# A change to a kernel

A Trainium2 kernel in raw Bass. Each change is traced through the code before it is run; then its result is given, and at the end why.

## The inputs

From the reference program:

~~~python
kernel_name = 'mk_sandwich_d4_jaxref_r8_0198a7'
~~~

The reference program's inputs, by name, type and shape:

~~~text
L0_attn_x: float32 [8, 256, 128]
L0_attn_w_q: float32 [128, 1024]
L0_attn_w_k: float32 [128, 1024]
L0_attn_w_v: float32 [128, 2048]
L0_attn_w_a: float32 [128, 16]
L0_attn_w_b: float32 [128, 16]
L0_attn_w_g: float32 [128, 2048]
L0_attn_w_out: float32 [2048, 128]
L0_attn_A_log: float32 [16]
L0_attn_dt_bias: float32 [16]
L0_attn_conv_q: float32 [1024, 4]
L0_attn_conv_k: float32 [1024, 4]
L0_attn_conv_v: float32 [2048, 4]
L0_attn_norm_w: float32 [128]
L0_ffn_wqkv: float32 [2, 128, 1536]
L0_ffn_q_scale: float32 [2, 64]
L0_ffn_k_scale: float32 [2, 64]
L0_ffn_wo: float32 [2, 512, 128]
L0_ffn_ln_g: float32 [2, 128]
L0_ffn_ln_b: float32 [2, 128]
L0_ffn_w1: float32 [2, 128, 682]
L0_ffn_b1: float32 [2, 682]
L0_ffn_w2: float32 [2, 341, 128]
L0_ffn_b2: float32 [2, 128]
L1_attn_W1_q: float32 [64, 256]
L1_attn_W2_q: float32 [64, 256]
L1_attn_W1_k: float32 [64, 128]
L1_attn_W2_k: float32 [64, 128]
L1_attn_Wv: float32 [128, 128]
L1_attn_bv: float32 [128]
L1_attn_Wo: float32 [128, 128]
L1_attn_bo: float32 [128]
L1_ffn_w1_w: float32 [512, 128]
L1_ffn_w1_s: float32 [512]
L1_ffn_w2_w: float32 [512, 128]
L1_ffn_w2_s: float32 [512]
L1_ffn_h1_w: float32 [512, 512]
L1_ffn_h1_s: float32 [512]
L1_ffn_h2_w: float32 [512, 512]
L1_ffn_h2_s: float32 [512]
L1_ffn_w3_w: float32 [128, 512]
L1_ffn_w3_s: float32 [128]
L2_attn_Wq: float32 [128, 1024]
L2_attn_Wk: float32 [128, 1024]
L2_attn_Wv: float32 [128, 1024]
L2_attn_Wo: float32 [1024, 128]
L2_ffn_gate_W: float32 [128, 8]
L2_ffn_gate_b: float32 [8]
L2_ffn_expert_W: float32 [8, 128, 128]
L2_ffn_expert_b: float32 [8, 128]
L3_attn_ln1_w: float32 [128]
L3_attn_ln1_b: float32 [128]
L3_attn_ln2_w: float32 [128]
L3_attn_ln2_b: float32 [128]
L3_attn_m1_W_in: float32 [512, 128]
L3_attn_m1_conv_w: float32 [256, 4]
L3_attn_m1_conv_b: float32 [256]
L3_attn_m1_W_xp: float32 [136, 256]
L3_attn_m1_W_dt: float32 [256, 8]
L3_attn_m1_dt_b: float32 [256]
L3_attn_m1_A_log: float32 [256, 64]
L3_attn_m1_D: float32 [256]
L3_attn_m1_W_out: float32 [128, 256]
L3_attn_m2_W_in: float32 [512, 128]
L3_attn_m2_conv_w: float32 [256, 4]
L3_attn_m2_conv_b: float32 [256]
L3_attn_m2_W_xp: float32 [136, 256]
L3_attn_m2_W_dt: float32 [256, 8]
L3_attn_m2_dt_b: float32 [256]
L3_attn_m2_A_log: float32 [256, 64]
L3_attn_m2_D: float32 [256]
L3_attn_m2_W_out: float32 [128, 256]
L3_ffn_w_gate: int32 [384, 128]
L3_ffn_w_up: int32 [384, 128]
L3_ffn_w_down: int32 [128, 384]
~~~

## The kernel

This version passes the check below. Parts that the changes do not touch are left out, as marked.

~~~python
from contextlib import ExitStack
import concourse.bass as bass
from concourse import mybir
F32 = mybir.dt.float32
BF16 = mybir.dt.bfloat16
I32 = mybir.dt.int32
ALU = mybir.AluOpType
ACT = mybir.ActivationFunctionType
AXX = mybir.AxisListType.X
P = 128
B, T, D = 8, 256, 128
NT = B * T // P
TPB = T // P
PAD = 4
LNEPS = 1e-5
class Core:
    def __init__(self, nc, dram, ctx):
        self.nc, self.dram, self.parts, self.cleared = nc, dram, 0, []
        sb = lambda name, shape, dt=F32: ctx.enter_context(nc.sbuf_tensor(name, shape, dt))
        self.banks = ctx.enter_context(nc.psum_tensor("banks", [P, 8, 512], F32))
        self.bank = [self.banks[:, i, :] for i in range(8)]
        self.X = sb("residual", [P, NT, D])
        self.Y = sb("block_out", [P, NT, D])
        self.HT = sb("norm_featmajor", [P, B, PAD + T])
        self.H = sb("norm", [P, NT, D])
        self.ident = sb("ident", [P, P])
class Part:
# ... lines 28 to 33 left out
    def sb(self, name, shape, dt=F32):
        return self.ctx.enter_context(self.nc.sbuf_tensor(f"{name}_{self.id}", shape, dt))
    def sem(self, name):
        self.sems.append(self.nc.alloc_semaphore(f"{name}_{self.id}"))
        return self.sems[-1]
# ... lines 39 to 46 left out
def over(ap, n):
    return ap.unsqueeze(len(ap.shape)).to_broadcast([*ap.shape, n])
# ... lines 49 to 53 left out
        loaded = p.sem("loaded")
# ... lines 55 to 72 left out
def layer_norm_steps(nc, dve, src, stats, mv, rstd, var_ready, rstd_ready, r, apply):
    HALF = NT // 2
# ... lines 75 to 88 left out
def normalise(k, add_y=False, make_ht=True, src=None, affine=None, norm=True, meanwhile=None):
# ... lines 90 to 92 left out
    with Part(k) as p:
# ... lines 94 to 97 left out
        H = k.H
        var_ready, rstd_ready = p.sem("var"), p.sem("rstd")
        tile_ready, h_ready, turned = p.sem("tile"), p.sem("h"), p.sem("turned")
# ... lines 101 to 156 left out
def ffn_ternary(k, add_y):
# ... lines 158 to 160 left out
    with Part(k) as p:
# ... lines 162 to 168 left out
        loaded, w3_loaded = p.sem("loaded"), p.sem("w3_loaded")
# ... lines 170 to 180 left out
        with nc.Block() as block:
# ... lines 182 to 207 left out
            def _(act):
                act.wait_ge(loaded, 48)
                with act.Fori(0, NCH) as c:
                    for ob in range(KB):
                        act.wait_ge(pair, c * KB + ob + 1)
                        nc.scalar.activation(gate[:, ob, :], k.bank[ob][:], ACT.Silu,
                                             scale=sc[:, 0, ob:ob + 1]).then_inc(gated, 1)
                    for l in range(2):
                        for ob in range(KB):
                            act.wait_ge(lin[l], c * KB + ob + 1)
                            nc.scalar.activation(hid[l + 1][:, ob, :], k.bank[4 * l + ob][:], ACT.Gelu,
                                                 scale=sc[:, 2 + l, ob:ob + 1]).then_inc(gelu[l], 1)
# ... lines 220 to 244 left out
        loaded, scaled = p.sem("loaded"), p.sem("scaled")
# ... lines 246 to 289 left out
def lay_out_experts(i, d, np):
    E = 8
# ... lines 292 to 297 left out
def ffn_experts(k, add_y):
# ... lines 299 to 301 left out
    with Part(k) as p:
# ... lines 303 to 305 left out
        S, M, W, V = (p.sb(n, [P, NT, E]) for n in ("score", "mask", "weight", "tmp"))
# ... lines 307 to 309 left out
        AT = p.sb("weighted_act", [P, 2, E, D])
# ... lines 311 to 315 left out
        loaded, gates, clipped, exped = p.sem("loaded"), p.sem("gates"), p.sem("clipped"), p.sem("exped")
# ... lines 317 to 320 left out
        turned = k.bank[6][:, P:2 * P]
# ... lines 322 to 324 left out
        def weights(sp):
# ... lines 326 to 328 left out
            sp.dma_start(iota[:], k.dram["iota8"].partition_broadcast(P)).then_inc(loaded, 16)
            sp.dma_start(eb[:], k.dram["l2f_eb"]).then_inc(loaded, 16)
        normalise(k, add_y, meanwhile=weights)
        with nc.Block() as block:
            @block.tensor
            def _(pe):
# ... lines 335 to 353 left out
                nc.tensor.transpose(turned, W[:].rearrange("p t e -> p (t e)"), k.ident[:]).then_inc(w_turned, 1)
# ... lines 355 to 363 left out
            def _(act):
                def weigh(t):
                    n = t // 2
                    if t >= STAGED:
                        act.wait_ge(experts, t + 1)
                    if n > 1:
                        act.wait_ge(added, n - 1)
                    for e in range(E):
                        src = ZS[:, t, e] if t < STAGED else by_expert(pair(t))[:, e]
                        i = nc.scalar.activation(AT[:, n % 2, e], src, ACT.Identity, scale=W[:, t, e:e + 1])
                    i.then_inc(taken_act, 1)
                def bias(n):
                    act.wait_ge(biases, n + 1)
                    nc.scalar.activation(BS[:, FOUR * n:FOUR * (n + 1), :], bias_bank(n).rearrange("p (t d) -> p t d", d=D),
                                         ACT.Copy).then_inc(biased, 1)
                act.wait_ge(experts, 1)
                nc.scalar.activation(ZS[:, 0], by_expert(pair(0)), ACT.Copy).then_inc(staged, 1)
                act.wait_ge(clipped, 1)
                nc.scalar.activation(W[:], S[:], ACT.Exp).then_inc(exped, 1)
                for t in range(1, STAGED):
                    act.wait_ge(experts, t + 1)
                    nc.scalar.activation(ZS[:, t], by_expert(pair(t)), ACT.Copy).then_inc(staged, 1)
                act.wait_ge(w_turned, 1)
                nc.scalar.activation(WT[:], turned, ACT.Copy).then_inc(wt_ready, 1)
# ... lines 388 to 397 left out
            def _(pool):
# ... lines 399 to 403 left out
                def add_up(t):
                    n = t // 2
                    pool.wait_ge(taken_act, n + 1)
                    v.tensor_tensor(HS[:], AT[:, n % 2, 0:4], AT[:, n % 2, 4:8], ALU.add).then_inc(added, 1)
# ... lines 408 to 418 left out
            def _(dve):
# ... lines 420 to 426 left out
                v.tensor_reduce(r[:], S[:], AXX, ALU.max)
                dve.drain()
                v.tensor_tensor(S[:], S[:], over(r[:], E), ALU.subtract).then_inc(clipped, 1)
                v.memset(M[:], 0.0)
                dve.wait_ge(exped, 1)
                v.tensor_reduce(r[:], W[:], AXX, ALU.add)
# ... lines 433 to 435 left out
                v.tensor_tensor(W[:], W[:], over(r[:], E), ALU.mult)
                dve.drain()
                for n in range(TOPK):
                    left = W if n == 0 else S
                    v.tensor_reduce(r[:], left[:], AXX, ALU.max)
                    dve.drain()
                    v.tensor_tensor(V[:], left[:], over(r[:], E), ALU.is_equal)
                    dve.drain()
                    v.scalar_tensor_tensor(out=V[:], in0=V[:], scalar=-100.0, in1=across(iota[:], NT),
                                           op0=ALU.mult, op1=ALU.add)
                    dve.drain()
                    v.tensor_reduce(r[:], V[:], AXX, ALU.min)
                    dve.drain()
                    v.tensor_tensor(V[:], V[:], over(r[:], E), ALU.is_equal)
                    dve.drain()
                    v.tensor_add(M[:], M[:], V[:])
                    if n < TOPK - 1:
                        v.scalar_tensor_tensor(out=S[:], in0=V[:], scalar=-2.0, in1=left[:], op0=ALU.mult, op1=ALU.add)
# ... lines 454 to 456 left out
                v.tensor_reduce(r[:], W[:], AXX, ALU.add)
# ... lines 458 to 460 left out
                v.scalar_tensor_tensor(out=W[:], in0=W[:], scalar=1.0 / TOPK, in1=over(r[:], E),
# ... lines 462 to 464 left out
                def weigh(t):
                    n = t // 2
                    if t < STAGED:
                        dve.wait_ge(staged, t + 1)
                        v.tensor_tensor(DT[:, n % 3], ZS[:, t], over(W[:, t, :], D), ALU.mult)
                    else:
                        dve.wait_ge(experts, t + 1)
                        v.tensor_tensor(DT[:, n % 3], by_expert(pair(t)), over(W[:, t, :], D),
                                        ALU.mult).then_inc(taken_dve, 1)
                def add_up(t):
                    n = t // 2
                    v.tensor_reduce(k.Y[:, t], DT[:, n % 3].rearrange("p e d -> p d e"), AXX, ALU.add).then_inc(summed, 1)
                weigh(0)
                for t in range(2, NT, 2):
                    weigh(t)
                    dve.drain()
                    add_up(t - 2)
                dve.drain()
                add_up(NT - 2)
def lay_out_flash(i, d, np):
    for n in "qkv":
        d[f"l2a_w{n}"] = i[f"L2_attn_W{n}"]
    d["l2a_wo"] = by_blocks(i["L2_attn_Wo"])
    d["l2a_forget"] = np.tile(np.array([-3e38, 0, 0, 0], np.float32), 4)
    d["l2a_keep"] = np.tile(np.array([0, 1, 1, 1], np.float32), 4)
def flash_attn(k, add_y):
    nc, H, DK, NJ = k.nc, 16, 64, 4
# ... lines 492 to 523 stand in the diff
            with eng.Fori(1, B // 2 - 1) as i:
                batch(2 * i, 0, 2 * i + 1, 2 * i - 1)
# ... lines 526 to 740 stand in the diff
                                  i["L1_attn_Wv"].T], 1)
    d["l1a_wprev"] = np.concatenate([wq[0][D:], wq[1][D:]], 1)
    d["l1a_wo"] = i["L1_attn_Wo"].T
    d["l1a_bias"] = np.stack([i["L1_attn_bv"], i["L1_attn_bo"]])
    d["causal"] = np.triu(np.ones((P, P), np.float32))
def plucker_attn(k, add_y):
    nc, H, LC = k.nc, 16, 6
    DH, SLOT = D // H, 32
    G = H // 4
    PAIRS = [(0, slice(1, 4), slice(0, 3)), (1, slice(2, 4), slice(3, 5)), (2, slice(3, 4), slice(5, 6))]
    JSIGN = [1.0, -1.0, 1.0, 1.0, -1.0, 1.0]
    with Part(k) as p:
        wx, wprev, wo = p.sb("wx", [P, 4 * 64 + D]), p.sb("wprev", [P, 2 * 64]), p.sb("wo", [P, D])
        bias = p.sb("bias", [P, 2, D])
        causal = p.sb("causal", [P, P])
        xb = p.sb("x_batch", [P, 1 + T])
        pts = p.sb("points", [P, TPB, 2, 2, H, 4])
        HALF, STEP = H // 2, P + DH
        v = p.sb("v_spread", [P, TPB * H * P + P // 2])
        v_of = lambda kt, h: v[:, (kt * H + h) * P:(kt * H + h + 1) * P]
        diagonal = lambda kt, a: v[:, (kt * H + a * HALF) * P:(kt * H + a * HALF) * P + HALF * STEP].rearrange(
            "p (h x) -> p h x", x=STEP)
        ln, ln2 = p.sb("lines", [P, TPB * 2, H, LC]), p.sb("lines2", [P, TPB * 2, H, LC])
        nrm, half = p.sb("norms", [P, TPB * 2, H]), p.sb("minus_half", [P, TPB * 2, H])
        qk = p.sb("lines_padded", [P, 2, TPB, H, SLOT])
        qkT = p.sb("lines_featmajor", [P, 2, G, T])
        E = p.sb("probs", [P, 2, 4, T + P])
        rsum = p.sb("rsum", [P // 2, 2, T])
        OT = p.sb("heads_out_featmajor", [P, T])
        loaded, xb_ready, proj = p.sem("loaded"), p.sem("xb_ready"), p.sem("proj")
        sq_ready, norm_ready, lines_ready = p.sem("sq_ready"), p.sem("norm_ready"), p.sem("lines_ready")
        turned, t_act, t_dve = p.sem("turned"), p.sem("t_act"), p.sem("t_dve")
        scores, exped, masked, heads = p.sem("scores"), p.sem("exped"), p.sem("masked"), p.sem("heads")
        ot_ready, final, done = (p.sem(n) for n in ("ot_ready", "final", "done"))
        zeroed, v_ready = p.sem("zeroed"), p.sem("v_ready")
        out_bank = lambda a: k.bank[6 + a][:, 0:T]
        def weights(sp):
            sp.dma_start(wx[:], k.dram["l1a_wx"]).then_inc(loaded, 16)
            sp.dma_start(wprev[:], k.dram["l1a_wprev"]).then_inc(loaded, 16)
            sp.dma_start(wo[:], k.dram["l1a_wo"]).then_inc(loaded, 16)
            sp.dma_start(bias[:], k.dram["l1a_bias"].partition_broadcast(P)).then_inc(loaded, 16)
            sp.dma_start(causal[:], k.dram["causal"]).then_inc(loaded, 16)
        normalise(k, add_y, meanwhile=weights)
        with nc.Block() as block:
            @block.tensor
            def _(pe):
                pe.wait_ge(loaded, 80)
                def out_of(pe, b, g):
                    s, a = g % 2, g // 2
                    pe.wait_ge(masked, b * G + g + 1)
                    if g == 0 and not (isinstance(b, int) and b == 0):
                        pe.wait_ge(ot_ready, 2 * b)
                    if g == 2 and not (isinstance(b, int) and b == 0):
# ... lines 794 to 799 left out
                    i.then_inc(heads, 1)
                def project(pe, b):
                    pe.wait_ge(xb_ready, b + 1)
                    for t in range(TPB):
                        o = k.bank[4 + t]
                        nc.tensor.matmul(o[:, 0:384], xb[:, 1 + t * P:1 + (t + 1) * P], wx[:], start=True, stop=False)
                        i = nc.tensor.matmul(o[:, 0:128], xb[:, t * P:(t + 1) * P], wprev[:], start=False, stop=True)
                    i.then_inc(proj, 1)
                def turn_lines(b):
                    pe.wait_ge(lines_ready, b + 1)
                    for n in range(4):
# ... lines 811 to 814 left out
                        i.then_inc(turned, 1)
                def score(b, g):
                    if g > 0:
                        pe.wait_ge(exped, b * G + g)
# ... lines 819 to 827 left out
                    i.then_inc(scores, 1)
                def last_projection(b):
                    pe.wait_ge(ot_ready, 2 * b + 2)
                    for t in range(TPB):
                        i = nc.tensor.matmul(k.bank[7][:, 256 + t * D:256 + (t + 1) * D], OT[:, t * P:(t + 1) * P], wo[:],
                                             start=True, stop=True)
                    i.then_inc(final, 1)
                def batch(b, behind, before):
                    turn_lines(b)
                    if behind is not None:
                        pe.wait_ge(v_ready, b + 1)
                        project(pe, behind)
                    if before is not None:
                        last_projection(before)
                    score(b, 0)
                    for g in range(1, G):
                        score(b, g)
                        out_of(pe, b, g - 1)
                    out_of(pe, b, G - 1)
# ... lines 847 to 853 left out
            def _(act):
                with act.Fori(0, B) as b:
                    for n in (0, 2):
                        act.wait_ge(turned, b * 4 + n + 1)
                        nc.scalar.activation(qkT[:, n // 2, :, 0:P], k.bank[n].rearrange("p (g t) -> p g t", g=G),
                                             ACT.Copy).then_inc(t_act, 1)
                    for g in range(G):
                        s = g % 2
                        act.wait_ge(scores, b * G + g + 1)
                        if g > 1:
                            act.wait_ge(heads, b * G + g - 1)
                        nc.scalar.activation(E[:, s], k.banks[:, 0:4, 0:T + P], ACT.Exp, scale=LC ** -0.5).then_inc(exped, 1)
# ... lines 866 to 881 left out
            def _(dve):
# ... lines 883 to 885 left out
                def load_x(b):
                    vv.tensor_copy(xb[:], k.HT[:, bass.ds(b, 1), PAD - 1:PAD + T].rearrange("p a t -> p (a t)")).then_inc(xb_ready, 1)
                def points(b):
                    dve.wait_ge(proj, b + 1)
# ... lines 890 to 928 left out
                def mask(b, g):
                    dve.wait_ge(exped, b * G + g + 1)
                    for c in (0, T):
                        at = E[:, g % 2, :, c:c + P]
# ... lines 933 to 944 left out
                def batch(b, behind, before):
# ... lines 946 to 976 left out
def lay_out_window(i, d, np):
# ... lines 978 to 980 left out
    for l in range(2):
        d[f"l0f_wqkv{l}"] = i["L0_ffn_wqkv"][l]
        qk = np.stack([i["L0_ffn_q_scale"][l], i["L0_ffn_k_scale"][l]])
# ... lines 984 to 1017 left out
        mats = p.sb("shift", [P, 2, P])
        loaded, moved = p.sem("loaded"), p.sem("moved")
# ... lines 1020 to 1040 left out
def window_attention_layer(k, l, add_y):
    nc, H, DK, HALF = k.nc, 8, 64, 32
    CB, HG, NU, W0, W1 = H * DK // P, 4, 2, P, 192
    with Part(k) as p:
        wqkv, wo = p.sb("wqkv", [P, 3 * 512]), p.sb("wo", [P, CB, D])
        qks, rot, tab = p.sb("qk_scales", [P, 2, 2, DK]), p.sb("rotary", [P, TPB, 2, 2, DK]), p.sb("table", [P, TPB, 2, 2, DK])
        band = p.sb("band", [P, W0 + W1])
        xb = p.sb("x_batch", [P, T])
        sq = p.sb("squares", [P, TPB, 2, 512])
        ss, half = p.sb("norms", [P, TPB, 2, H]), p.sb("minus_half", [P, TPB * 2 * H])
        qn, qr, qk = (p.sb(n, [P, TPB, 2, H, DK]) for n in ("qk_normed", "qk_turned_part", "qk_rotated"))
# ... lines 1052 to 1054 left out
        S = p.sb("scores", [P, 2, HG, W0 + W1])
        E = p.sb("probs", [P, 2, HG, W0 + T])
        mx, rs = p.sb("rowmax", [P, 2, HG, TPB]), p.sb("rowsum", [P, 2, HG, TPB])
        ET = p.sb("probs_keymajor", [P, NU, HG * 3, P])
        TB = (4, 0)
        O = p.sb("heads_out", [P, TPB, 512])
        OT = p.sb("heads_out_featmajor", [P, CB, T])
# ... lines 1062 to 1081 left out
        with nc.Block() as block:
            @block.tensor
            def _(pe):
                pe.wait_ge(q["loaded"], 80)
                def score(b, u):
                    for h in range(HG):
                        hd = HG * u + h
                        rows, c = slice(hd % 2 * DK, (hd % 2 + 1) * DK), hd // 2
                        nc.tensor.matmul(k.bank[h][:, 0:W0], qkT[rows, 0, c, 0:P], qkT[rows, 1, c, 0:P], start=True, stop=True)
                        nc.tensor.matmul(k.bank[h][:, W0:W0 + W1], qkT[rows, 0, c, P:T], qkT[rows, 1, c, DK:T],
                                         start=True, stop=True).then_inc(q["scores"], 1)
                def turn(b, u):
                    pe.wait_ge(q["exped"], b * NU + u + 1)
                    for n in range(HG * 3):
                        i = nc.tensor.transpose(k.bank[TB[u] + n // 4][:, n % 4 * P:(n % 4 + 1) * P],
                                                E[:, u, n // 3, n % 3 * P:(n % 3 + 1) * P], k.ident[:])
                        if n % 4 == 3:
                            i.then_inc(q["p_turned"], 1)
# ... lines 1100 to 1109 left out
                def project(b, t):
                    if t == 0:
                        pe.wait_ge(q["xb_ready"], b + 1)
                    else:
                        pe.wait_ge(q["read_out"], b * TPB + t)
                    for n in range(3):
                        i = nc.tensor.matmul(k.bank[4 + n][:], xb[:, t * P:(t + 1) * P], wqkv[:, n * 512:(n + 1) * 512],
                                             start=True, stop=True)
                    i.then_inc(q["proj"], 1)
                def batch(b, behind):
# ... lines 1120 to 1161 left out
            def _(act):
                def read_out(b, t):
                    act.wait_ge(q["proj"], b * TPB + t + 1)
                    nc.scalar.activation(raw[:, t], k.banks[:, 4:7, :], ACT.Copy).then_inc(q["read_out"], 1)
                def batch(b, behind):
# ... lines 1167 to 1225 left out
            def _(dve):
                vv = nc.vector
                dve.sem_inc(q["heads_out"], 1)
# ... lines 1229 to 1231 left out
                def load_x(b):
                    x = lambda lo, at: k.HT[lo:lo + 64, bass.ds(b, 1), at:at + T].rearrange("p a t -> p (a t)")
                    vv.tensor_copy(xb[0:64, :], x(0, PAD))
                    vv.tensor_copy(xb[64:128, :], x(64, PAD - 1))
                    dve.drain()
                    vv.engine_nop().then_inc(q["xb_ready"], 1)
# ... lines 1238 to 1276 left out
                def out(b, u):
                    dve.wait_ge(q["heads"], b * NU + u + 1)
                    vv.reciprocal(rs[:, u], rs[:, u])
                    dve.drain()
                    for t in range(TPB):
                        i = vv.tensor_tensor(O[:, t, u * 256:(u + 1) * 256].rearrange("p (h d) -> p h d", d=DK),
                                             hout[:, t], over(rs[:, u, :, t], DK), ALU.mult)
                    i.then_inc(q["heads_out"], 1)
                def batch(b, behind):
# ... lines 1286 to 1321 left out
        shifted, affine = p.sb("shifted", [P, NT, D]), p.sb("affine", [P, 2, D])
        loaded, pair, gated, prod, down, out = (p.sem(n) for n in ("loaded", "pair", "gated", "prod", "down", "out"))
# ... lines 1324 to 1387 left out
def gated_delta(k, add_y):
    normalise(k, add_y)
    nc, H, DK, DV, HG = k.nc, 16, 64, 128, 4
    NG = H // HG
# ... lines 1392 to 1394 left out
    LAG, DEPTH, RING, BK, BLOCKS = 2, 4, 4, 16, 8
    with Part(k) as p:
        wq, wk, wv = p.sb("wq", [P, KD]), p.sb("wk", [P, KD]), p.sb("wv", [P, VD])
        wg, wout = p.sb("wg", [P, VD]), p.sb("wout", [P, H, D])
        tri, hide, ident = p.sb("tri", [P, 2, P]), p.sb("hide", [P, P], BF16), p.sb("ident_bf16", [P, P], BF16)
# ... lines 1400 to 1404 left out
        qk, v = p.sb("qk", [P, RING, 4, T]), p.sb("v", [P, RING, TPB, HG, DV])
        AT, PT = p.sb("A_turned", [P, RING, TPB, HG, P]), p.sb("QK_turned", [P, RING, TPB, HG, P])
        ktok = p.sb("k_tokens", [P, RING, 2, P])
        xb = p.sb("x_batch", [P, T])
# ... lines 1409 to 1411 left out
        snb, sp, rq2 = (p.sb(n, [P, RING, TPB, HG]) for n in ("minus_beta_k", "beta_k", "q_power"))
        Tm, TT = p.sb("inv", [P, 2, TPB, HG, P]), p.sb("inv_turned", [P, 2, TPB, HG, P])
        step4, step5, step6 = (p.sb(f"steps{l}", [P, TPB, HG, P]) for l in (4, 5, 6))
        N, U = p.sb("blocks", [64, BK, BK]), p.sb("blocks_inv", [64, BK, BK])
        tmp = p.sb("block_products", [64, BK, BK])
        wd, S = p.sb("weighted", [P, HG, DV]), p.sb("state", [P, 2, DV])
# ... lines 1418 to 1425 left out
        blocks = nc.dram_tensor("delta_blocks", (2, BLOCKS, TPB * HG, BK, BK), F32).ap()
# ... lines 1427 to 1495 left out
                def decays(a, c):
                    qa = a[0]
                    wait(pe, "rD", 2 * qa + c + 1)
                    wait(pe, "AP", 2 * qa)
                    mm(k.bank[6 + c], tri[:, 1, :], flat(rD[:, c]), start=True, stop=False)
                    mm(k.bank[6 + c], ident[:], across(hide[:], HG), start=False, stop=True).then_inc(q["Dps"], 1)
# ... lines 1502 to 1874 left out
                def weigh(e):
                    qe, b, hg = e
                    wait(pool, "z", 2 * qe + 1)
                    wait(pool, "Sps", qe)
                    alone()
                    tt(wd[:], v[:, hg, 0], over(col(dlast, e, 0), DV), ALU.mult).then_inc(q["wd"], 1)
# ... lines 1881 to 1923 left out
                def load_x(a):
                    qa, b, hg = a
                    wait(dve, "gps", 2 * (qa - LAG))
                    dve.sem_inc(q["through_dve"], 1)
                    vv.tensor_copy(xb[:], k.HT[:, bass.ds(b, 1), PAD:].rearrange("p a t -> p (a t)")).then_inc(q["xb"], 1)
# ... lines 1929 to 1992 left out
                    vv.tensor_scalar(sp[:, hg], snb[:, hg], -1.0, None, ALU.mult).then_inc(q["sp"], 1)
# ... lines 1994 to 2086 left out
    nc, H, TH = k.nc, 16, NT * 16
    wab, al = p.sb("wab", [P, 2 * H]), p.sb("alog_dtbias", [P, 2, H])
# ... lines 2089 to 2159 left out
                v.tensor_copy(m["ident"][:], k.ident[:])
# ... lines 2161 to 2163 left out
def lay_out_mamba(i, d, np):
    E, N, R = 2 * D, 64, D // 16
# ... lines 2166 to 2174 left out
        bm, cm = xp[R:R + N], xp[R + N:]
# ... lines 2176 to 2185 left out
        loaded = own.sem("loaded")
# ... lines 2187 to 2226 left out
SN, SE = 64, 2
# ... lines 2228 to 2255 left out
        r1 = p.sb("rest", [P, SCH])
# ... lines 2257 to 2390 left out
def mamba_scan(k, m, mem):
# ... lines 2392 to 2394 left out
    with Part(k) as p:
# ... lines 2396 to 2405 left out
        CBANK, BBANK, ABANK, LEAD, AHEAD = 2, 3, 4, 4, 2
# ... lines 2407 to 2451 left out
                def step(c, n, s):
                    if ahead(c, n, LEAD):
                        b_row(*ahead(c, n, LEAD))
                    if ahead(c, n, 1):
                        c_row(*ahead(c, n, 1))
                    if isinstance(n, int) and n == 0:
                        open_sums(c)
                    add_up(c, n, s % 2)
                    if isinstance(n, int) and n == SN - 1:
                        close_sums(c)
# ... lines 2462 to 2487 left out
                def step(c, n, s):
                    if ahead(c, n, AHEAD):
                        decay(*ahead(c, n, AHEAD), (s + AHEAD) % NS)
                    copy_c(c, n, s)
                    if ahead(c, n, LEAD):
                        copy_b(*ahead(c, n, LEAD), s)
# ... lines 2494 to 2521 left out
                def step(c, n, s):
                    if ahead(c, n, AHEAD):
                        times_b(*ahead(c, n, AHEAD), s + AHEAD)
                    times_c(c, n, s)
# ... lines 2526 to 2554 left out
                def step(c, n, s):
                    if ahead(c, n, 1):
                        scan(*ahead(c, n, 1), (s + 1) % NS)
                    if c and isinstance(n, int) and n == 0:
                        gate(c - 1)
                    times_c(c, n, s)
# ... lines 2561 to 2596 left out
def blocks():
    return [gated_delta, window_attn, plucker_attn, ffn_ternary, flash_attn, ffn_experts, bi_mamba, ffn_int8]
def build_program(nc, dram, todo=None):
# ... lines 2600 to 2634 left out
    dram = {n: nc.dram_tensor(f"in_{n}", a.shape, mybir.dt.from_np(a.dtype), kind="ExternalInput").ap()
            for n, a in arrays.items()}
# ... lines 2637 to 2640 left out
~~~

## The check

Each version is built for the chip and then run in the instruction-level simulator with its race detector on. The run must end, and the outputs must be finite and agree with the reference within bounds. A version can fail by a data race, a semaphore race, a deadlock, NaN or inf, wrong values, a read of memory that it has not written, or a refusal by the build. The simulator fills memory that was never written with NaN and refuses most reads of bytes that still belong to an earlier tile.

## Change 1, to the kernel above

~~~diff
--- before.py
+++ after.py
@@ -492,32 +492,33 @@
     C = H * DK
     CB = C // P
     HG = 4
-    units = [(g, t) for g in range(H // HG) for t in range(TPB)]
-    NU = len(units)
+    NP = H // HG
     with Part(k) as p:
         w = {n: p.sb("w" + n, [P, C]) for n in "qkv"}
         wo = p.sb("wo", [P, CB, D])
-        forget = p.sb("forget", [P, 16])
-        xb = p.sb("x_batch", [P, T])
+        forget = p.sb("forget", [P, 32])
+        xb = p.sb("x_batch", [P, 2, T])
         qk2 = p.sb("qk_featmajor", [P, 2, 2, CB, T])
         v2 = p.sb("v", [P, 2, TPB, C])
-        S = p.sb("probs", [P, 2, HG, T])
+        S = p.sb("probs", [P, 2, 2, HG, T])
         SW = p.sb("weighted", [P, 2, HG, T])
         PT = p.sb("weighted_keymajor", [P, 2, HG * TPB, P])
-        OT = p.sb("heads_out_featmajor", [P, CB, T])
-        bm, m, al, ls, rs, f = (p.sb(n, [P, 2, 16]) for n in ("bm", "m", "alpha", "l", "rowsum", "f"))
+        OT = p.sb("heads_out_featmajor", [P, 2, CB, T])
+        bm, m, al, ls, rs, f = (p.sb(n, [P, 2, 32]) for n in ("bm", "m", "alpha", "l", "rowsum", "f"))
         later = lambda x, s: x[:, s, :].rearrange("p (h j) -> p h j", j=NJ)[:, :, 1:]
         sooner = lambda x, s: x[:, s, :].rearrange("p (h j) -> p h j", j=NJ)[:, :, 0:NJ - 1]
         loaded, xb_ready = p.sem("loaded"), p.sem("xb_ready")
         proj, projected = p.sem("proj"), p.sem("projected")
-        scores, shifted, exped = p.sem("scores"), p.sem("shifted"), p.sem("exped")
+        scores, shifted, exped, alphas = p.sem("scores"), p.sem("shifted"), p.sem("exped"), p.sem("alphas")
         w_ready, weighted, turned, pt_ready = p.sem("w_ready"), p.sem("weighted"), p.sem("turned"), p.sem("pt_ready")
         heads, heads_out = p.sem("heads"), p.sem("heads_out")
         final = p.sem("final")
         qk_flat = [qk2[:, n].rearrange("p a c t -> p (a c t)") for n in range(2)]
         v_flat = [v2[:, n].rearrange("p a c -> p (a c)") for n in range(2)]
         dest = lambda slot, n: (qk_flat if n < 8 else v_flat)[slot][:, n % 8 * 512:(n % 8 + 1) * 512]
-        FILLS = ((0, 1), (2, 3), (4, 5), (6, 7), (8,), (9,), (10,), (11,))
+        scores_of = lambda u: k.banks[:, 2 * u:2 * u + 2, :].rearrange("p b (a t) -> p (b a) t", t=T // NJ)
+        blocks = lambda x: x.rearrange("p h (j t) -> p (h j) t", j=NJ)
+        FIRST = (0, 4, 1, 5, 2, 6, 3, 7, 8, 10, 9, 11)
         def batches(eng, batch):
             batch(0, 0, 1, None)
             batch(1, 1, 2, 0)
@@ -526,215 +527,240 @@
                 batch(2 * i + 1, 1, 2 * i + 2, 2 * i)
             batch(B - 2, 0, B - 1, B - 3)
             batch(B - 1, 1, None, B - 2)
+        def of_pair(op, b, slot, before, j, stage, *rest):
+            if j >= stage:
+                if b is not None:
+                    op(b, slot, j - stage, *rest)
+            elif before is not None:
+                op(before, 1 - slot, j - stage + NP, *rest)
         def weights(sp):
             for n in "qkv":
                 sp.dma_start(w[n][:], k.dram[f"l2a_w{n}"]).then_inc(loaded, 16)
-            sp.dma_start(forget[:], k.dram["l2a_forget"].partition_broadcast(P)).then_inc(loaded, 16)
+            for n in range(2):
+                sp.dma_start(forget[:, 16 * n:16 * n + 16], k.dram["l2a_forget"].partition_broadcast(P)).then_inc(loaded, 16)
             sp.dma_start(wo[:], k.dram["l2a_wo"]).then_inc(loaded, 16)
         normalise(k, add_y, meanwhile=weights)
         with nc.Block() as block:
             @block.tensor
             def _(pe):
-                pe.wait_ge(loaded, 80)
-                def project(b, slot, n):
-                    if n == 0:
+                pe.wait_ge(loaded, 96)
+                def project(b, slot, n, i, o):
+                    if i == 0:
                         pe.wait_ge(xb_ready, b + 1)
-                    if n > 0 or not isinstance(b, int) or b > 0:
-                        pe.wait_ge(projected, b * 12 + n)
-                    o = k.bank[7]
                     if n < 8:
                         for h in range(2):
                             c = n % 4 * 2 + h
-                            i = nc.tensor.matmul(o[:, h * T:(h + 1) * T], w["qk"[n // 4]][:, c * P:(c + 1) * P], xb[:],
-                                                 start=True, stop=True)
+                            mm = nc.tensor.matmul(o[:, h * T:(h + 1) * T], w["qk"[n // 4]][:, c * P:(c + 1) * P], xb[:, slot],
+                                                  start=True, stop=True)
                     else:
                         t, h = (n - 8) // 2, (n - 8) % 2
-                        i = nc.tensor.matmul(o, xb[:, t * P:(t + 1) * P], w["v"][:, h * 512:(h + 1) * 512],
-                                             start=True, stop=True)
-                    i.then_inc(proj, 1)
-                def score(b, slot, u):
-                    g, t = units[u]
-                    s = u % 2
-                    if u == 0:
+                        mm = nc.tensor.matmul(o, xb[:, slot, t * P:(t + 1) * P], w["v"][:, h * 512:(h + 1) * 512],
+                                              start=True, stop=True)
+                    mm.then_inc(proj, 1)
+                def fill(behind, slot, n):
+                    if behind is not None:
+                        pe.wait_ge(projected, behind * 12 + n)
+                        project(behind, 1 - slot, n, n, k.bank[7])
+                def score(b, slot, j, u):
+                    if j == 0 and not (isinstance(b, int) and b == 0):
                         pe.wait_ge(projected, b * 12 + 8)
-                    pe.wait_ge(shifted, b * NU + u + 1)
+                    if not (isinstance(b, int) and b == 0 and j == 0):
+                        pe.wait_ge(shifted, (b * NP + j - 1) * 2 + u + 1)
                     for h in range(HG):
-                        c, r = (g * HG + h) // 2, (g * HG + h) % 2 * DK
-                        i = nc.tensor.matmul(k.bank[2 * s + h % 2][:, h // 2 * T:(h // 2 + 1) * T],
-                                             qk2[r:r + DK, slot, 0, c, t * P:(t + 1) * P], qk2[r:r + DK, slot, 1, c, :],
-                                             start=True, stop=True)
-                    i.then_inc(scores, 1)
-                def turn(b, u):
-                    s = u % 2
-                    pe.wait_ge(weighted, b * NU + u + 3)
-                    pe.wait_ge(pt_ready, b * NU + u + 1)
+                        c, r = (j * HG + h) // 2, h % 2 * DK
+                        mm = nc.tensor.matmul(k.bank[2 * u + h % 2][:, h // 2 * T:(h // 2 + 1) * T],
+                                              qk2[r:r + DK, slot, 0, c, u * P:(u + 1) * P], qk2[r:r + DK, slot, 1, c, :],
+                                              start=True, stop=True)
+                    mm.then_inc(scores, 1)
+                def turn(b, slot, j, u):
+                    n = (b * NP + j) * 2 + u
+                    pe.wait_ge(weighted, n + 1)
+                    if not (isinstance(n, int) and n == 0):
+                        pe.wait_ge(pt_ready, n)
                     for h in range(HG):
                         for kt in range(TPB):
-                            n = h * TPB + kt
-                            i = nc.tensor.transpose(k.bank[4 + n // 4][:, n % 4 * P:(n % 4 + 1) * P],
-                                                    SW[:, s, h, kt * P:(kt + 1) * P], k.ident[:])
-                    i.then_inc(turned, 1)
-                def values(b, slot, u):
-                    g, t = units[u]
-                    s = u % 2
-                    pe.wait_ge(pt_ready, b * NU + u + 2)
-                    pe.wait_ge(heads_out, b * NU + u + 1)
-                    if u == 0:
-                        pe.wait_ge(projected, b * 12 + 12)
+                            at = h * TPB + kt
+                            mm = nc.tensor.transpose(k.bank[4 + at // 4][:, at % 4 * P:(at % 4 + 1) * P],
+                                                     SW[:, u, h, kt * P:(kt + 1) * P], k.ident[:])
+                    mm.then_inc(turned, 1)
+                def last_projection(slot, parts):
+                    for n in parts:
+                        t, c = n // CB, n % CB
+                        mm = nc.tensor.matmul(k.bank[6][:, 256 + t * D:256 + (t + 1) * D], OT[:, slot, c, t * P:(t + 1) * P],
+                                              wo[:, c, :], start=c == 0, stop=c == CB - 1)
+                    return mm
+                def values(b, slot, j, u):
+                    n = (b * NP + j) * 2 + u
+                    pe.wait_ge(pt_ready, n + 1)
+                    if not (isinstance(n, int) and n == 0):
+                        pe.wait_ge(heads_out, n)
                     for h in range(HG):
-                        hd = g * HG + h
+                        hd = j * HG + h
                         at = h % 2 * 2 + h // 2
                         for kt in range(TPB):
-                            i = nc.tensor.matmul(k.bank[6][h % 2 * DK:(h % 2 + 1) * DK, h // 2 * P:(h // 2 + 1) * P],
-                                                 v2[:, slot, kt, hd * DK:(hd + 1) * DK], PT[:, s, at * TPB + kt, :],
-                                                 start=kt == 0, stop=kt == TPB - 1)
-                    i.then_inc(heads, 1)
-                def last_projection(b):
-                    pe.wait_ge(heads_out, b * NU + NU + 1)
-                    for t in range(TPB):
-                        for c in range(CB):
-                            i = nc.tensor.matmul(k.bank[6][:, 256 + t * D:256 + (t + 1) * D], OT[:, c, t * P:(t + 1) * P],
-                                                 wo[:, c, :], start=c == 0, stop=c == CB - 1)
-                    i.then_inc(final, 1)
+                            mm = nc.tensor.matmul(k.bank[6][h % 2 * DK:(h % 2 + 1) * DK, h // 2 * P:(h // 2 + 1) * P],
+                                                  v2[:, slot, kt, hd * DK:(hd + 1) * DK], PT[:, u, at * TPB + kt, :],
+                                                  start=kt == 0, stop=kt == TPB - 1)
+                    if u == 1 and j % 2 == 0 and not (isinstance(b, int) and b == 0):
+                        mm = last_projection(1 - slot, range(4 * j, 4 * j + 8))
+                    mm.then_inc(heads, 1)
+                def step(b, slot, behind, before, j):
+                    fill(behind, slot, 3 * j)
+                    of_pair(turn, b, slot, before, j, 3, 1)
+                    if not (isinstance(b, int) and b == 0 and j == 0):
+                        of_pair(score, b, slot, before, j, 0, 0)
+                    of_pair(values, b, slot, before, j, 3, 0)
+                    fill(behind, slot, 3 * j + 1)
+                    if not (isinstance(b, int) and b == 0 and j == 0):
+                        of_pair(score, b, slot, before, j, 0, 1)
+                    of_pair(turn, b, slot, before, j, 2, 0)
+                    fill(behind, slot, 3 * j + 2)
+                    of_pair(values, b, slot, before, j, 3, 1)
                 def batch(b, slot, behind, before):
-                    more = behind is not None
-                    for u in range(NU):
-                        if more:
-                            project(behind, 1 - slot, FILLS[u][0])
-                        if u + 2 < NU:
-                            score(b, slot, u + 2)
-                        elif more:
-                            score(behind, 1 - slot, u + 2 - NU)
-                        if more and len(FILLS[u]) > 1:
-                            project(behind, 1 - slot, FILLS[u][1])
-                        turn(b, u)
-                        if u > 0:
-                            values(b, slot, u - 1)
-                        elif before is not None:
-                            values(before, 1 - slot, NU - 1)
-                        if u == 1 and before is not None:
-                            last_projection(before)
-                for n in range(12):
-                    project(0, 0, n)
-                score(0, 0, 0)
-                score(0, 0, 1)
+                    for j in range(NP):
+                        step(b, slot, behind, before, j)
+                for i, n in enumerate(FIRST):
+                    if i >= 4:
+                        pe.wait_ge(projected, i - 3)
+                    project(0, 0, n, i, k.bank[4 + i % 4])
+                    if i == 3:
+                        pe.wait_ge(projected, 2)
+                        score(0, 0, 0, 0)
+                        score(0, 0, 0, 1)
+                pe.wait_ge(projected, 12)
                 batches(pe, batch)
-                values(B - 1, 1, NU - 1)
-                last_projection(B - 1)
+                for j in range(3):
+                    step(None, 0, None, B - 1, j)
+                pe.wait_ge(heads_out, B * NP * 2)
+                last_projection(1, range(2 * CB)).then_inc(final, 1)
             @block.scalar
             def _(act):
-                act.sem_inc(pt_ready, 1)
-                act.sem_inc(heads_out, 1)
-                def read_out(b, slot, n):
-                    act.wait_ge(proj, b * 12 + n + 1)
-                    nc.scalar.activation(dest(slot, n), k.bank[7], ACT.Copy).then_inc(projected, 1)
-                def evacuate(b, u):
-                    s = u % 2
-                    act.wait_ge(turned, b * NU + u + 3)
-                    for h in range(2):
-                        i = nc.scalar.activation(PT[:, s, 4 * h:4 * h + 4, :],
-                                                 k.bank[4 + h][:].rearrange("p (a q) -> p a q", q=P), ACT.Copy)
-                    i.then_inc(pt_ready, 1)
-                def out(b, u):
-                    g, t = units[u]
-                    act.wait_ge(heads, b * NU + u + 1)
-                    nc.scalar.activation(OT[:, 2 * g:2 * g + 2, t * P:(t + 1) * P],
+                def read_out(b, slot, n, i, o):
+                    act.wait_ge(proj, b * 12 + i + 1)
+                    nc.scalar.activation(dest(slot, n), o, ACT.Copy).then_inc(projected, 1)
+                def drained(behind, slot, n):
+                    if behind is not None:
+                        read_out(behind, 1 - slot, n, n, k.bank[7])
+                def load_x(b, slot):
+                    nc.scalar.activation(xb[:, slot], k.HT[:, bass.ds(b, 1), PAD:PAD + T].rearrange("p a t -> p (a t)"),
+                                         ACT.Copy).then_inc(xb_ready, 1)
+                def decays(b, slot, j):
+                    act.wait_ge(shifted, (b * NP + j) * 2 + 1)
+                    nc.scalar.activation(later(al, j % 2), later(al, j % 2), ACT.Exp, scale=DK ** -0.5).then_inc(alphas, 1)
+                def exps(b, slot, j, u):
+                    act.wait_ge(shifted, (b * NP + j) * 2 + u + 1)
+                    nc.scalar.activation(S[:, j % 2, u], S[:, j % 2, u], ACT.Exp, scale=DK ** -0.5).then_inc(exped, 1)
+                def evacuate(b, slot, j, u, h):
+                    if h == 0:
+                        act.wait_ge(turned, (b * NP + j) * 2 + u + 1)
+                    i = nc.scalar.activation(PT[:, u, 4 * h:4 * h + 4, :],
+                                             k.bank[4 + h][:].rearrange("p (a q) -> p a q", q=P), ACT.Copy)
+                    if h == 1:
+                        i.then_inc(pt_ready, 1)
+                def out(b, slot, j, u):
+                    act.wait_ge(heads, (b * NP + j) * 2 + u + 1)
+                    if j == 2 and u == 1 and not (isinstance(b, int) and b == 0):
+                        out_block(b - 1)
+                    nc.scalar.activation(OT[:, slot, 2 * j:2 * j + 2, u * P:(u + 1) * P],
                                          k.bank[6][:, 0:2 * P].rearrange("p (c t) -> p c t", t=P), ACT.Copy).then_inc(heads_out, 1)
                 def out_block(b):
-                    act.wait_ge(final, b + 1)
                     nc.scalar.activation(k.Y[:, bass.ds(b * TPB, TPB), :],
                                          k.bank[6][:, 256:].rearrange("p (t d) -> p t d", d=D), ACT.Copy)
+                def step(b, slot, behind, before, j):
+                    drained(behind, slot, 3 * j)
+                    of_pair(evacuate, b, slot, before, j, 3, 1, 0)
+                    of_pair(exps, b, slot, before, j, 1, 1)
+                    of_pair(evacuate, b, slot, before, j, 3, 1, 1)
+                    of_pair(out, b, slot, before, j, 3, 0)
+                    drained(behind, slot, 3 * j + 1)
+                    of_pair(evacuate, b, slot, before, j, 2, 0, 0)
+                    of_pair(decays, b, slot, before, j, 1)
+                    of_pair(evacuate, b, slot, before, j, 2, 0, 1)
+                    drained(behind, slot, 3 * j + 2)
+                    of_pair(exps, b, slot, before, j, 0, 0)
+                    of_pair(out, b, slot, before, j, 3, 1)
                 def batch(b, slot, behind, before):
-                    for u in range(NU):
-                        s = u % 2
-                        act.wait_ge(shifted, b * NU + u + 3)
-                        nc.scalar.activation(later(al, s), later(al, s), ACT.Exp, scale=DK ** -0.5)
-                        nc.scalar.activation(S[:, s], S[:, s], ACT.Exp, scale=DK ** -0.5).then_inc(exped, 1)
-                        if u > 0:
-                            evacuate(b, u - 1)
-                        elif before is not None:
-                            evacuate(before, NU - 1)
-                        if behind is not None:
-                            for n in FILLS[u]:
-                                read_out(behind, 1 - slot, n)
-                        if u == 2 and before is not None:
-                            out_block(before)
-                        if u > 1:
-                            out(b, u - 2)
-                        elif before is not None:
-                            out(before, NU - 2 + u)
-                for n in range(12):
-                    read_out(0, 0, n)
+                    for j in range(NP):
+                        if j == 1 and behind is not None and not (isinstance(behind, int) and behind == B - 1):
+                            load_x(behind + 1, slot)
+                        step(b, slot, behind, before, j)
+                load_x(0, 0)
+                load_x(1, 1)
+                for i, n in enumerate(FIRST):
+                    read_out(0, 0, n, i, k.bank[4 + i % 4])
                 batches(act, batch)
-                evacuate(B - 1, NU - 1)
-                out(B - 1, NU - 2)
-                out(B - 1, NU - 1)
+                for j in range(3):
+                    step(None, 0, None, B - 1, j)
+                act.wait_ge(final, 1)
                 out_block(B - 1)
             @block.gpsimd
             def _(pool):
-                pool.sem_inc(weighted, 2)
-                with pool.Fori(0, B) as b:
-                    for u in range(NU):
-                        s = u % 2
-                        pool.wait_ge(w_ready, b * NU + u + 1)
-                        pool.wait_ge(turned, b * NU + u + 1)
-                        nc.gpsimd.tensor_tensor(SW[:, s].rearrange("p h (j t) -> p (h j) t", j=NJ),
-                                                S[:, s].rearrange("p h (j t) -> p (h j) t", j=NJ),
-                                                over(f[:, s, :], T // NJ), ALU.mult).then_inc(weighted, 1)
+                def weight(b, j, u):
+                    n = (b * NP + j) * 2 + u
+                    if u == 0:
+                        pool.wait_ge(w_ready, b * NP + j + 1)
+                    if not (isinstance(b, int) and n < 2):
+                        pool.wait_ge(turned, n - 1)
+                    nc.gpsimd.tensor_tensor(blocks(SW[:, u]), blocks(S[:, j % 2, u]),
+                                            over(f[:, j % 2, 16 * u:16 * u + 16], T // NJ), ALU.mult).then_inc(weighted, 1)
+                def batch(b):
+                    for j in range(NP):
+                        weight(b, j, 0)
+                        weight(b, j, 1)
+                batch(0)
+                with pool.Fori(1, B) as b:
+                    batch(b)
             @block.vector
             def _(dve):
                 vv = nc.vector
-                dve.sem_inc(shifted, 2)
-                dve.sem_inc(turned, 2)
-                dve.wait_ge(loaded, 80)
-                def shift(b, u):
-                    s = u % 2
-                    dve.wait_ge(scores, b * NU + u + 1)
-                    for h in range(2):
-                        vv.tensor_reduce(bm[:, s, 8 * h:8 * h + 8], k.bank[2 * s + h][:].rearrange("p (a t) -> p a t", a=8),
-                                         AXX, ALU.max)
+                def maxima(b, slot, j, u):
+                    dve.wait_ge(scores, (b * NP + j) * 2 + u + 1)
+                    vv.tensor_reduce(bm[:, j % 2, 16 * u:16 * u + 16], scores_of(u), AXX, ALU.max)
+                def running_max(b, slot, j):
+                    s = j % 2
                     dve.drain()
                     vv.tensor_tensor_scan(m[:, s, :], forget[:], bm[:, s, :], 0.0, ALU.add, ALU.max)
                     dve.drain()
                     vv.tensor_tensor(later(al, s), sooner(m, s), later(m, s), ALU.subtract)
-                    dve.wait_ge(weighted, b * NU + u + 1)
-                    for h in range(2):
-                        i = vv.tensor_tensor(S[:, s, 2 * h:2 * h + 2, :].rearrange("p h (j t) -> p (h j) t", j=NJ),
-                                             k.bank[2 * s + h][:].rearrange("p (a t) -> p a t", a=8),
-                                             over(m[:, s, 8 * h:8 * h + 8], T // NJ), ALU.subtract)
-                    i.then_inc(shifted, 1)
-                def weigh(b, u):
-                    s = u % 2
-                    dve.wait_ge(exped, b * NU + u + 1)
-                    vv.tensor_reduce(rs[:, s, :], S[:, s].rearrange("p h (j t) -> p (h j) t", j=NJ), AXX, ALU.add)
-                    dve.drain()
+                def shift(b, slot, j, u):
+                    n = (b * NP + j) * 2 + u
+                    if not (isinstance(b, int) and n < 4):
+                        dve.wait_ge(weighted, n - 3)
+                    vv.tensor_tensor(blocks(S[:, j % 2, u]), scores_of(u), over(m[:, j % 2, 16 * u:16 * u + 16], T // NJ),
+                                     ALU.subtract).then_inc(shifted, 1)
+                def row_sums(b, slot, j, u):
+                    dve.wait_ge(exped, (b * NP + j) * 2 + u + 1)
+                    vv.tensor_reduce(rs[:, j % 2, 16 * u:16 * u + 16], blocks(S[:, j % 2, u]), AXX, ALU.add)
+                def factors(b, slot, j):
+                    s = j % 2
+                    dve.wait_ge(alphas, b * NP + j + 1)
                     vv.tensor_tensor_scan(ls[:, s, :], al[:, s, :], rs[:, s, :], 0.0, ALU.mult, ALU.add)
                     dve.drain()
                     vv.reciprocal(f[:, s, :], ls[:, s, :])
                     dve.drain()
                     f4 = f[:, s, :].rearrange("p (h j) -> p h j", j=NJ)
                     vv.tensor_tensor(f4[:, :, 0:3], f4[:, :, 0:3], later(al, s), ALU.mult)
-                    for j in (2, 1, 0):
+                    for n in (2, 1, 0):
                         dve.drain()
-                        i = vv.tensor_tensor(f4[:, :, j], f4[:, :, j], f4[:, :, j + 1], ALU.mult)
+                        i = vv.tensor_tensor(f4[:, :, n], f4[:, :, n], f4[:, :, n + 1], ALU.mult)
                     i.then_inc(w_ready, 1)
-                def load_x(b):
-                    vv.tensor_copy(xb[:], k.HT[:, bass.ds(b, 1), PAD:PAD + T].rearrange("p a t -> p (a t)")).then_inc(xb_ready, 1)
+                def step(b, slot, behind, before, j):
+                    of_pair(shift, b, slot, before, j, 1, 1)
+                    of_pair(row_sums, b, slot, before, j, 1, 0)
+                    of_pair(maxima, b, slot, before, j, 0, 0)
+                    of_pair(row_sums, b, slot, before, j, 1, 1)
+                    of_pair(maxima, b, slot, before, j, 0, 1)
+                    of_pair(running_max, b, slot, before, j, 0)
+                    of_pair(shift, b, slot, before, j, 0, 0)
+                    of_pair(factors, b, slot, before, j, 1)
                 def batch(b, slot, behind, before):
-                    if behind is not None:
-                        dve.wait_ge(proj, b * 12 + 12)
-                        load_x(behind)
-                    for u in range(NU):
-                        if u + 1 < NU:
-                            shift(b, u + 1)
-                        elif behind is not None:
-                            shift(behind, 0)
-                        weigh(b, u)
+                    for j in range(NP):
+                        step(b, slot, behind, before, j)
                 vv.memset(al[:], 0.0)
+                dve.wait_ge(loaded, 96)
                 dve.drain()
-                load_x(0)
-                shift(0, 0)
                 batches(dve, batch)
+                step(None, 0, None, B - 1, 0)
 def lay_out_plucker(i, d, np):
     wq = [i["L1_attn_W1_q"].T, i["L1_attn_W2_q"].T]
     d["l1a_wx"] = np.concatenate([wq[0][:D], wq[1][:D], i["L1_attn_W1_k"].T, i["L1_attn_W2_k"].T,
~~~

### Trace

1. The hunks, in order.
- Setup: `units`, `NU` and `FILLS` go. `NP` = 4, `forget` is 32 wide, `xb` and `OT` get two slots, `S` gets [2, 2, HG, T], the statistics are [P, 2, 32], the semaphore `alphas` is new, and so are `scores_of`, `blocks` and `FIRST`.
- `of_pair` shifts an operation by `stage` steps. `weights` sends six DMAs.
- PE: projections start on banks 4-7, then use bank 7. Scores use banks 0-3, `turn` uses 4-5, `values` and `last_projection` use 6.
- ACT: now does `load_x`, `decays`, half evacuations and `out_block` inside `out`.
- Pool: `weight`, batch 0 outside the loop.
- DVE: `shift` and `weigh` become `maxima`, `running_max`, `shift`, `row_sums` and `factors`, with one epilogue `step`.

2. Space. The part holds `w` 12288 + `wo` 4096 + `xb` 2048 + `qk2` 32768 + `v2` 16384 + `S` 16384 + `SW` 8192 + `PT` 8192 + `OT` 16384 + small 1664 = 118400 bytes per partition. The Core's tensors add 33408. That is about 152 KB, far from the roughly 208 KiB usable. What else is live at that point is left out.

3. Loads. Three weights, two `forget` halves and `wo` make 6 × 16 = 96, and `wait_ge(loaded, 96)` stands on PE and DVE. Closed.

4. PE prologue. `FIRST` = 0, 4, 1, 5, ...; entry i goes to bank 4 + i%4, and from i = 4 it waits for `projected` ≥ i-3. Entry 4 reuses bank 4 after read 1; entry 11 waits for 8. After i = 3, `wait_ge(projected, 2)` covers chunks 0 and 4, which are q and k blocks c = 0, 1, all that heads 0-3 need. `wait_ge(projected, 12)` then frees banks 4-7.

5. Is `v2` overwritten under `values`? In batch b, `fill` n = 8 is issued in step 2 before `values(before, .., 3, 1)`. That read takes heads 12-15, columns 768-1023; n = 8 fills columns 0-511 of t = 0. Heads 0-7 were read by step 0. n = 9 comes in step 3, after the last values in PE order, and its read-out waits for `proj`. Disjoint or ordered.

6. Does batch 7, with no fills, have its v before reading? `values(7, .., 0, 0)` waits for `pt_ready` 57, which ACT raises after `drained` 11 of batch 7 in its own queue, a strict FIFO by the Trainium skill's PSUM page. Closed.

7. Bank 6. `values` n waits for `heads_out` ≥ n, so ACT has read tile n-1. `last_projection` for j = 0 does parts 0-7 (t = 0), for j = 2 parts 8-15 (t = 1). Each accumulation is contiguous, and a start flag clears bits, not data, so t = 0 survives. `values(b, .., 0, 1)` waits for 8b+1, hence all heads of b-1 are in `OT[1-slot]`. `out_block(b-1)` runs in `out(b, 2, 1)`, before the increment that lets PE write again. The last one uses `final`.

8. `PT`, `SW`, `S`, `f`. PE order is turn 1, values 0, turn 2, values 1, turn 3, so `turned` for n implies values n-2 is done. Pool waits for `turned` ≥ n-1, so `SW[:, u]` is free. DVE `shift` n waits for `weighted` ≥ n-3, the previous user of the same S quarter. Before `factors(2)` writes `f[:, 0]`, `shift(2, 1)` (n = 5) has waited for `weighted` 2. Closed.

9. Deadlock, steps 0 to 3. Step 1: `score(1, 1)` needs `shifted` 2, from DVE's first instruction of that step. Step 2: `turn(0, 0)` needs `weighted` 1, fed by `factors(0)` at the end of DVE step 1, fed by `decays(0)` in ACT step 1. ACT `exps(2, 0)` needs `shifted` 5, whose `shift` needs `weighted` 1. Step 3: `turn(1, 0)` needs `pt_ready` 2 and `weighted` 3; `values(0, 1)` needs `heads_out` 1 from `out(0, 0)`. Every wait points to an earlier place. In general `shift(J, 0)` needs `weight(J-2, 0)`, fed by DVE step J-1. No cycle.

10. `xb`. ACT loads 0 and 1, then `load_x(behind + 1, slot)` at j = 1, covering 2 to 7. Batch b's projections out of that slot finished in batch b-1, as ACT read them all out. Closed.

11. DVE hazards between its own instructions. `running_max` has a drain before the scan over `bm` and one before `later(al, s)`. `factors` begins:
`dve.wait_ge(alphas, b * NP + j + 1)`
`vv.tensor_tensor_scan(ls[:, s, :], al[:, s, :], rs[:, s, :], ...)`.
The removed `weigh` had `dve.drain()` between the `tensor_reduce` into `rs` and this scan. Who separates them now? In a normal step the order is `row_sums(J-1, 1)`, `maxima(J, 1)`, `running_max(J)` with two drains, `shift(J, 0)`, `factors(J-1)`. The drains of `running_max` do it.

12. The last trip: `step(None, 0, None, B - 1, 0)`. With j = 0 and b = None:
- `shift`, stage 1, goes to `before`: tile (7, 3, 1).
- `row_sums(7, 3, 0)` runs.
- `maxima`, stage 0: `j >= stage` and b is None, nothing issued.
- `row_sums(7, 3, 1)` writes `rs[:, 1, 16:32]`.
- `maxima`, `running_max` and `shift(.., 0)` are skipped, their drains with them.
- `factors(7, 3)` scans `rs[:, 1, 0:32]`.
So the scan directly follows the reduction that writes half of its input, with only the wait on `alphas` ≥ 32 between.

13. Can that wait order it? `alphas` 32 comes from ACT `decays(7, 3)`, which waits for `shifted` 63. ACT reaches it after `exps(7, 3, 1)`, which waits for `shifted` 64, that is `shift(7, 3, 1)`, issued before both row sums. Nothing that ACT has waited for by then follows a row sum of tile (7, 3), so no path leads from the end of `row_sums(7, 3, 1)` to the scan. The Trainium skill's VectorE page says that the implicit flush does not make a same-engine read after write safe; there a semaphore or an intervening op removes the stale read, and neither of these, nor an explicit drain, stands here. Followed to a failure.

14. Remaining DVE places. `memset(al)` is drained before use. Inside `factors` each dependent pair has a drain. `rs[s]` is rewritten two steps later. The shape of `scores_of` (16 × 64 over two banks, stride 512 = 8 × 64) matches `forget` and the head order `h % 2 * 2 + h // 2`.

15. Forecast. Banks, slots, counts and the pipeline's waits hold. The one fault is certain on every schedule: in the DVE epilogue `factors(7, 3)` reads `rs` that the instruction before it writes, unordered, because the skipped `running_max` carried the only drains. The race detector should report a data race on the `rowsum` buffer near the end of the flash block.

Verdict before the run: it fails with a data race (chance of passing: 8 in 100).

### Result

The version failed with a data race.

~~~text
RaceCondition: Single-core race (core 0)
READ(rowsum_19) without proper synchronization with prior op WRITE(rowsum_19) which is DVE instruction #4726, but this READ is only synchronized with DVE instructions through #4725.
Prior Instruction I-12953 : DVE TensorReduce wait:S[exped_19]>=63 out=[dt.float32@rowsum_19_set+32:[[64, 128], [1, 16]]] in=[dt.float32@probs_19_set+2048:[[4096, 128], [64, 16], [1, 64]]] op=AluOpType.add axis=AxisListType.X 
Current Instruction I-12957 : DVE TensorScalarPtr wait:S[alphas_19]>=32 out=[dt.float32@l_19_set+32:[[64, 128], [1, 32]]] in=[dt.float32@alpha_19_set+32:[[64, 128], [1, 32]], 0, dt.float32@rowsum_19_set+32:[[64, 128], [1, 32]]] op0=AluOpType.mult reverse0=False op1=AluOpType.add reverse1=False apply_transpose=False is_tensor_scalar_addr=False is_scalar_tensor_tensor=True is_tensor_tensor_scan=True negate_second_output=False 
~~~

## Trying a fix

Step 12 found this. The READ of `rowsum_19` by I-12957, the scan waiting for `alphas_19` 32, is `factors(7, 3)`; the unsynchronized WRITE, I-12953 waiting for `exped_19`, is a row sum of the same last `step`. A drain must stand before that scan, inside `factors`, whichever operations the step skips.

~~~diff
--- before.py
+++ after.py
@@ -734,4 +734,5 @@
                 def factors(b, slot, j):
                     s = j % 2
+                    dve.drain()
                     dve.wait_ge(alphas, b * NP + j + 1)
                     vv.tensor_tensor_scan(ls[:, s, :], al[:, s, :], rs[:, s, :], 0.0, ALU.mult, ALU.add)
~~~

The drain finishes both row sums before the scan reads all 32 columns of `rs`, in the epilogue as in every other step. It adds no semaphore, count or space, and DVE already issued those instructions, so no wait cycle arises. The remaining risk is a second fault hidden behind this one: `out_block(B - 1)`, the last projection, or a later value check. The race came in the last DVE step of the block, so most of its schedule has already run. Chance of passing: 88 in 100.

The patched version passed the check.

The run confirms, in the simulator, that the drain closes the race and that no second fault was hidden; the patched version was not run on a chip. The patch cures the fault but over-orders: in the other 31 calls of `factors` the drains of `running_max` already covered `rs`, and the scan now also waits for `shift(.., 0)`. "A drain must stand before that scan, inside `factors`" is too strict: one in the last `step`, or a semaphore from the row sums, would also do. No other printed place needs the same mend.

## Why change 1 failed

The rule is on the Trainium skill's VectorE page: the implicit flush does not make a same-engine read after write safe. Before the change, `weigh` drained straight after its reduction. On a chip (not run) the u = 1 half, next to the scan, can be read stale; the u = 0 half has an intervening DVE op, which that page found to remove staleness.

The trace in hindsight. Steps 11 to 13 decided it, and they hold: the steady-state drains belong to `running_max`, the epilogue skips it, and `alphas` 32 carries no order from either row sum of tile (7, 3).

The trace followed the u = 1 reduction, directly before the scan. The message names the u = 0 reduction, one DVE operation earlier. Both lack the same drain.

The total of 118400 bytes and the counts `shifted` 63 and 64, `alphas` 32 and `pt_ready` 57 recount correctly. The patched version differs from the failing one only by a drain, so its pass supports, in the simulator, the closures on bank 6, `v2`, the `S` quarters and deadlock. Step 2 left open what else is live, and the build answered that.

To carry over. When a software-pipelined loop relies on a drain inside one stage to order two operations of another stage, check the prologue and epilogue steps that skip that stage. A same-engine VectorE read after write there needs a drain between the two operations or a wait that is ordered after the producer's completion.
